# A change to a kernel

A Trainium2 kernel in Tile. Each change is traced through the code before it is run; then its result is given, and at the end why.

## The kernel

This version passes the check below. Lines that stand in the diff are not repeated here, as marked.

~~~python
from contextlib import ExitStack
import concourse.bass as bass
import concourse.tile as tile
from concourse import mybir
from concourse.masks import make_identity
from concourse._compat import with_exitstack
F32 = mybir.dt.float32
F32R = mybir.dt.float32r
BF16 = mybir.dt.bfloat16
I32 = mybir.dt.int32
U8 = mybir.dt.uint8
AF = mybir.ActivationFunctionType
ALU = mybir.AluOpType
AX = mybir.AxisListType
PSUM = bass.MemoryType.PSUM
# ... lines 16 to 22 stand in the diff
    ctx: ExitStack,
    tc: tile.TileContext,
    x: bass.AP,
    enc: bass.AP,
    mask: bass.AP,
    Wq: bass.AP,
    bq: bass.AP,
    Wk: bass.AP,
    bk: bass.AP,
    Wv: bass.AP,
    bv: bass.AP,
    Wo: bass.AP,
    bo: bass.AP,
    W_cross: bass.AP,
    shift_weights: bass.AP,
    gate: bass.AP,
    xWq: bass.AP,
    xWk: bass.AP,
    xWv: bass.AP,
    xWo: bass.AP,
    w_gate: bass.AP,
    w_up: bass.AP,
    w_down: bass.AP,
    out: bass.AP,
):
    nc = tc.nc
    B, S, D = x.shape
    S2 = enc.shape[1]
    H = gate.shape[0]
    HD = D // H
    MS = shift_weights.shape[1]
    HID = w_gate.shape[0]
    NC = D // P
    NG = H // 4
    NHP = H // 2
    NT = S // P
    CH = 512
    NQ = S // CH
    QT = CH // P
    NH = HID // P
    HPC = P // HD
    NA = HPC // 2
    SCALE = HD ** (-0.5)
# ... lines 66 to 71 stand in the diff
    def pair():
        return pp.tile([P, 2, CH], F32, tag="pair", name="pair")
    def single():
# ... lines 75 to 85 stand in the diff
    for half in range(2):
        for r in range(2):
            rows = slice(64 * r, 64 * r + 64)
            nc.gpsimd.memset(id2[rows, half], 1.0)
            nc.gpsimd.affine_select(
                out=id2[rows, half], in_=id2[rows, half], compare_op=ALU.is_equal,
                fill=0.0, base=64 * half, pattern=[[-1, P]], channel_multiplier=1,
            )
            for m, sgn in ((cm_qk, 1), (cm_kq, -1)):
                nc.gpsimd.memset(m[rows, half], 0.0)
                nc.gpsimd.affine_select(
                    out=m[rows, half], in_=m[rows, half], compare_op=ALU.is_ge,
# ... lines 98 to 105 stand in the diff
    nc.gpsimd.memset(blk, 1.0)
    for sgn, base in ((1, 0), (-1, HD - 1)):
        nc.gpsimd.affine_select(
            out=blk, in_=blk, compare_op=ALU.is_ge, fill=0.0, base=base,
            pattern=[[-HD * sgn, HPC]], channel_multiplier=sgn,
        )
    mpad = const.tile([P, QT, P], F32, name="mpad")
# ... lines 113 to 133 stand in the diff
    nc.scalar.dma_start(bv_b, bv.partition_broadcast(P))
    bqp = const.tile([P, NC], F32, name="bqp")
    bkp = const.tile([P, NC], F32, name="bkp")
    wqT = const.tile([P, NC, D], F32, name="wqT")
    wkT = const.tile([P, NC, D], F32, name="wkT")
    wvT = const.tile([P, NC, D], F32, name="wvT")
# ... lines 140 to 147 stand in the diff
    wdT = const.tile([P, NH, D], F32, name="wdT")
    xpool = ctx.enter_context(tc.tile_pool(name="xpool", bufs=2))
    def load_x(b):
        xt = xpool.tile([P, NT, D], F32, tag="x", name=f"x{b}")
        for n in range(NQ):
            nc.sync.dma_start(
                xt[:, n * QT : (n + 1) * QT, :],
                x[b, n * CH : (n + 1) * CH, :].rearrange("(t p) d -> p t d", p=P),
            )
        return xt
    x_next = load_x(0)
    stage_cm = tc.tile_pool(name="stage", bufs=1)
    stage = stage_cm.__enter__()
    def rows_in(src, n, dt, tag, eng):
# ... lines 162 to 167 stand in the diff
    wo_n = rows_in(Wo, NC, F32, "wo_n", nc.scalar)
    gt = stage.tile([P, NC], F32, name="gt")
    sw = stage.tile([P, NC, MS], F32, name="sw")
    wc = stage.tile([P, NC, HD], F32, name="wc")
    bqn = stage.tile([P, NC], F32, name="bqn")
    bkn = stage.tile([P, NC], F32, name="bkn")
    nc.scalar.dma_start(wc, W_cross.rearrange("(c h) f g -> (h f) c g", c=NC))
    with nc.allow_non_contiguous_dma(reason="small vectors, once"):
        nc.scalar.dma_start(bqn, bq.rearrange("(c p) -> p c", p=P))
        nc.sync.dma_start(bkn, bk.rearrange("(c p) -> p c", p=P))
        for c in range(NC):
            hs = slice(c * HPC, (c + 1) * HPC)
            nc.scalar.dma_start(
                gt[:, c : c + 1],
                gate[hs].unsqueeze(1).unsqueeze(2).to_broadcast([HPC, HD, 1]),
            )
            nc.sync.dma_start(
                sw[:, c, :],
                shift_weights[hs].unsqueeze(1).to_broadcast([HPC, HD, MS]),
            )
    gs = stage.tile([P, NC], F32, name="gs")
    nc.scalar.activation(gs, gt, AF.Sigmoid)
    g1 = stage.tile([P, NC], F32, name="g1")
    nc.vector.tensor_scalar(g1, gs, -1.0, 1.0, ALU.mult, ALU.add)
    bd = stage.tile([P, NC, P], F32, name="bd")
    for c in range(NC):
        mm = stage.tile([P, HPC, HD], F32, tag="mm", name="mm", bufs=2)
        for h in range(HPC):
            tz = stage.tile([P, HD, MS], F32, tag="tz", name="tz", bufs=2)
            nc.vector.tensor_copy(tz, sw[:, c, :].unsqueeze(1).to_broadcast([P, HD, MS]))
            nc.gpsimd.affine_select(
                out=tz, in_=tz, compare_op=ALU.is_equal, fill=0.0, base=-HD * h,
                pattern=[[-1, HD], [1, MS]], channel_multiplier=1,
            )
            nc.vector.tensor_reduce(mm[:, h, :], tz, AX.X, ALU.add)
        nc.vector.tensor_scalar(mm, mm, g1[:, c : c + 1], None, ALU.mult)
        wg_ = stage.tile([P, HD], F32, tag="wg_", name="wg_", bufs=2)
        nc.vector.tensor_scalar(wg_, wc[:, c, :], gs[:, c : c + 1], None, ALU.mult)
        nc.vector.tensor_tensor(
            mm, mm, wg_.unsqueeze(1).to_broadcast([P, HPC, HD]), ALU.add
        )
        nc.vector.tensor_scalar(mm, mm, SCALE, None, ALU.mult)
        nc.vector.tensor_tensor(
            mm, mm, blk.unsqueeze(2).to_broadcast([P, HPC, HD]), ALU.mult
        )
        nc.vector.tensor_copy(
            bd[:, c, :].rearrange("p (j f a) -> p j f a", j=2, f=HD),
            mm.rearrange("p (a j) f -> p j f a", j=2),
        )
    for ec in range(NC):
        t = single()
        for c in range(NC):
            nc.tensor.matmul(
                t[:, c * P : (c + 1) * P],
                wq_n[:, c, ec * P : (ec + 1) * P],
                bd[:, c, :],
                start=True, stop=True,
            )
        nc.vector.tensor_copy(wqT[:, ec, :], t[:, :D])
    t = single()
    for c in range(NC):
        nc.tensor.matmul(
            t[:, c : c + 1], bd[:, c, :], bqn[:, c : c + 1], start=True, stop=True
        )
    nc.vector.tensor_copy(bqp, t[:, :NC])
    t = single()
    nc.tensor.matmul(t[:, :NC], perm, bkn, start=True, stop=True)
    nc.vector.tensor_copy(bkp, t[:, :NC])
    def transposed(src, n, put):
        for fc in range(src.shape[2] // P):
            t = pair().rearrange("p a b -> p (a b)")
            for i in range(n):
                nc.tensor.transpose(
                    t[:, i * P : (i + 1) * P], src[:, i, fc * P : (fc + 1) * P], ident
                )
            put(fc, t[:, : n * P])
    def put_k(fc, t):
        for c in range(NC):
            nc.vector.tensor_copy(
                wkT[:, fc, c * P : (c + 1) * P].rearrange("p (j f a) -> p j f a", j=2, f=HD),
                t[:, c * P : (c + 1) * P].rearrange("p (a j f) -> p j f a", j=2, f=HD),
            )
    transposed(wk_n, NC, put_k)
    transposed(wv_n, NC, lambda fc, t: nc.vector.tensor_copy(wvT[:, fc, :], t))
    transposed(wo_n, NC, lambda fc, t: nc.vector.tensor_copy(woT[:, fc, :], t))
    stage_cm.__exit__(None, None, None)
    qk = ctx.enter_context(tc.tile_pool(name="qk", bufs=2))
    w4 = ctx.enter_context(tc.tile_pool(name="w4", bufs=4))
    wes = ctx.enter_context(tc.tile_pool(name="wes", bufs=6))
    wk2 = ctx.enter_context(tc.tile_pool(name="wk2", bufs=2))
    wk3 = ctx.enter_context(tc.tile_pool(name="wk3", bufs=2))
# ... lines 259 to 271 stand in the diff
        nc.sync.dma_start(en, enc.rearrange("b s d -> s b d"))
        enT = wes.tile([P, 2, CH], F32, tag="es", name="enT")[:, :, :SB]
        for c in range(NC):
            t = single()
            for b in range(B):
                nc.tensor.transpose(
                    t[:, b * S2 : (b + 1) * S2],
                    en[:, b, c * P : (c + 1) * P],
# ... lines 280 to 293 stand in the diff
            for c in range(NC):
                nc.tensor.matmul(
                    t[:S2, :D], enT[:, c, b * S2 : (b + 1) * S2], raw[1][:, c, :],
                    start=(c == 0), stop=(c == NC - 1),
                )
            nc.vector.tensor_copy(
                v2[:, b, : H * V1].rearrange("p (h w) -> p h w", w=V1)[:, :, 0:HD],
                t[:S2, :D].rearrange("p (h w) -> p h w", w=HD),
            )
        for w, wT in ((w_gate, wgT), (w_up, wuT), (w_down, wdT)):
            n_all, f = w.shape[0] // P, w.shape[1]
            step = max(1, 1024 // f)
            for n0 in range(0, n_all, step):
                n = min(step, n_all - n0)
                rows = w[n0 * P : (n0 + n) * P, :].rearrange("(n p) f -> p n f", p=P)
                wi = wide([P, n, f], "wi", I32)
                nc.sync.dma_start(wi, rows)
                wf = wide([P, n, f], "wf")
                nc.vector.tensor_scalar(wf, wi, 1.0 / 127.0, None, ALU.mult)
                transposed(
                    wf, n,
                    lambda fc, t, wT=wT, n0=n0, n=n: nc.vector.tensor_copy(
# ... lines 316 to 322 stand in the diff
            nc.vector.bn_stats(st[:, i, :], xt[:, n * QT + i, :])
            nc.vector.bn_aggr(mv[:, i, :], st[:, i, :])
        ve = small.tile([P, QT], F32, tag="ve", name="ve")
# ... lines 326 to 345 stand in the diff
        def rest(nat, g):
            t = single()
            for i in range(QT):
                nc.tensor.transpose(
                    t[:, i * P : (i + 1) * P], aS[:, i * P : (i + 1) * P], ident
                )
            tv = t.rearrange("p (i j w) -> p i j w", j=4, w=W)
            rd = small.tile([P, QT, 4], F32, tag="rd", name="rd")
            nc.vector.reciprocal(rd, tv[:, :, :, HD])
            nc.vector.tensor_tensor(
                nat[:, :, g * 4 * HD : (g + 1) * 4 * HD].rearrange(
                    "p i (j w) -> p i j w", w=HD
                ),
                tv[:, :, :, 0:HD],
                rd.unsqueeze(3).to_broadcast([P, QT, 4, HD]),
                ALU.mult,
# ... lines 362 to 375 stand in the diff
            for c in range(NC):
                nc.tensor.matmul(
                    t[:, i, :], aT[:, c, i * P : (i + 1) * P], w[:, c, :],
                    start=(c == 0), stop=(c == NC - 1),
# ... lines 380 to 403 stand in the diff
        for w, bias, order, name in (
# ... lines 405 to 417 stand in the diff
        for i in range(QT):
            for c in range(NC):
                nc.tensor.matmul(
                    t[:, i, :], xnT[:, c, i * P : (i + 1) * P], wvT[:, c, :],
                    start=(c == 0), stop=(c == NC - 1),
                )
        for i in range(QT):
            nc.vector.tensor_tensor(
                vs[:, i, : H * V1].rearrange("p (h w) -> p h w", w=V1)[:, :, 0:HD],
                t[:, i, :].rearrange("p (h w) -> p h w", w=HD),
                bv_b.rearrange("p (h w) -> p h w", w=HD),
                ALU.add,
            )
        xs = xt[:, n * QT : (n + 1) * QT, :]
        nc.gpsimd.tensor_tensor(
            xs, xs, bo_b.unsqueeze(1).to_broadcast([P, QT, D]), ALU.add
        )
        return (*got, vs)
    def self_attention(xt):
        qkv = [project(xt, n) for n in range(NQ)]
        steps = [(n, g) for n in range(NQ) for g in range(NG)]
        shifts = {}
        def maxima(n, g):
            q = qkv[n][0]
            nk = n + 1
            mt = small.tile([P, QT, 2, 2, nk], F32, tag="mt", name="mt")
            for i in range(QT):
                for kc in range(nk):
                    k = qkv[kc][1]
                    w = CH if kc < n else (i + 1) * P
                    for p in range(2):
                        hp = 2 * g + p
                        t = pair()
                        for j in range(2):
                            r = slice(64 * j, 64 * j + 64)
                            nc.tensor.matmul(
                                t[:, j, :w], q[r, hp, i * P : (i + 1) * P], k[r, hp, :w],
                                start=True, stop=True,
                            )
                        if kc == n:
                            for half in range(2):
                                for j in range(2):
                                    r = slice(64 * j, 64 * j + 64)
                                    nc.tensor.matmul(
                                        t[:, j, w - P : w], id2[r, half], cm_qk[r, half],
                                        start=False, stop=True, skip_group_check=True,
                                    )
                        nc.vector.tensor_reduce(mt[:, i, :, p, kc], t[:, :, :w], AX.X, ALU.max)
                        yield
            mv = mt.rearrange("q i j p k -> q (i j) p k")
            dst = mpad.rearrange("q i (j r) -> q (i j) r", j=2)[:, :, 0:4].rearrange(
                "q m (p d) -> q m p d", d=2
            )
            sh = [P, QT * 2, 2, 2]
            if nk == 1:
                nc.vector.tensor_copy(dst, mv[:, :, :, 0].unsqueeze(3).to_broadcast(sh))
            else:
                nc.vector.tensor_tensor(
                    dst, mv[:, :, :, 0].unsqueeze(3).to_broadcast(sh),
                    mv[:, :, :, 1].unsqueeze(3).to_broadcast(sh), ALU.max,
                )
            yield
            t = single()
            for i in range(QT):
# ... lines 482 to 488 stand in the diff
            shifts[n, g] = ms
            yield
        def all_maxima():
            for n, g in steps:
                yield from maxima(n, g)
        ahead = all_maxima()
        lag = []
        tails = []
        def pull(count):
            for _ in range(count):
                next(ahead, None)
        def weigh_older(keep):
            while len(lag) > keep:
                lag.pop(0)()
        def advance():
            for tail in list(tails):
                if next(tail, tails) is tails:
                    tails.remove(tail)
        def tail(acc, n, g, nat):
            rest = normalise(acc[0])
            yield
            rest(nat, g)
            if g == NG - 1:
                yield
                yield from out_proj(nat, woT, xt, n)
        def attend(n, g, nat):
            q = qkv[n][0]
            ms = shifts.pop((n, g))
            acc = []
            nk = (n + 1) * QT
            for kb in range(nk):
                kc, ki = divmod(kb, QT)
                k, vs = qkv[kc][1], qkv[kc][2]
                lo = max(kb - n * QT, 0) * P
                both = []
                for p in range(2):
                    hp = 2 * g + p
                    t = pair()
                    for j in range(2):
                        r = slice(64 * j, 64 * j + 64)
                        nc.tensor.matmul(
                            t[:, j, lo:], k[r, hp, ki * P : (ki + 1) * P], q[r, hp, lo:],
                            start=True, stop=False,
                        )
                    for j in range(2):
                        r = slice(64 * j, 64 * j + 64)
                        nc.tensor.matmul(
                            t[:, j, lo:], sel[r, p, :], ms[r, lo:], start=False, stop=True
                        )
                    if kb >= n * QT:
                        for half in range(2):
                            for j in range(2):
                                r = slice(64 * j, 64 * j + 64)
                                nc.tensor.matmul(
                                    t[:, j, lo : lo + P], id2[r, half], cm_kq[r, half],
                                    start=False, stop=True, skip_group_check=True,
                                )
                    es = wes.tile([P, 2, CH], F32, tag="es", name="es")
                    nc.scalar.activation(es[:, :, lo:], t[:, :, lo:], AF.Exp)
                    both.append(es)
                pull(1)
                def weigh(kb=kb, ki=ki, lo=lo, both=both, vs=vs):
                    if not acc:
                        acc.append(single())
                    for jj in range(4):
                        h = 4 * g + jj
                        nc.tensor.matmul(
                            acc[0][W * jj : W * (jj + 1), lo:],
                            vs[:, ki, V1 * h : V1 * h + W], both[jj // 2][:, jj % 2, lo:],
                            start=(kb == 0), stop=(kb == nk - 1),
                        )
                lag.append(weigh)
                weigh_older(1)
                advance()
                pull(1)
            pull(2)
            tails.append(tail(acc, n, g, nat))
        pull(2 * 4 + 2)
        nat = None
        for n, g in steps:
            if g == 0:
                nat = wide([P, QT, D], "nat")
            while (n, g) not in shifts:
                pull(1)
            attend(n, g, nat)
# ... lines 574 to 582 stand in the diff
                nc.tensor.matmul(
# ... lines 584 to 639 stand in the diff
        for hc in range(NH):
            if hc % 2 == 0:
                hT.append(wes.tile([P, 2, CH], F32, tag="es", name="hT"))
            t = pair()
            for k, w in enumerate((wgT, wuT)):
                for c in range(NC):
                    nc.tensor.matmul(
                        t[:, k, :], w[:, c, hc * P : (hc + 1) * P], xnT[:, c, :],
                        start=(c == 0), stop=(c == NC - 1),
                    )
            h = hT[hc // 2][:, hc % 2, :]
            nc.scalar.activation(h, t[:, 0, :], AF.Silu)
            nc.vector.tensor_tensor(h, h, t[:, 1, :], ALU.mult)
        t = pair().rearrange("p a (i d) -> p (a i) d", d=D)
        for i in range(QT):
            for hc in range(NH):
                nc.tensor.matmul(
                    t[:, i, :], hT[hc // 2][:, hc % 2, i * P : (i + 1) * P], wdT[:, hc, :],
                    start=(hc == 0), stop=(hc == NH - 1),
                )
        xs = xt[:, n * QT : (n + 1) * QT, :]
        nc.vector.tensor_tensor(xs, t, xs, ALU.add)
        nc.sync.dma_start(
            out[b, n * CH : (n + 1) * CH, :].rearrange("(t p) d -> p t d", p=P), xs
# ... lines 664 to 684 stand in the diff
    "x", "ctx_1024", "mask_BxSxS2_bk1",
    "L0_attn_Wq", "L0_attn_bq", "L0_attn_Wk", "L0_attn_bk", "L0_attn_Wv", "L0_attn_bv",
    "L0_attn_Wo", "L0_attn_bo", "L0_attn_W_cross", "L0_attn_shift_weights", "L0_attn_gate",
    "L0_xattn_Wq", "L0_xattn_Wk", "L0_xattn_Wv", "L0_xattn_Wo",
    "L0_ffn_w_gate", "L0_ffn_w_up", "L0_ffn_w_down",
]
_OUT = ((4, 1024, 256), "float32")
def kernel(**inputs):
    import numpy as _np
    import concourse.bacc as _bacc
    import concourse.tile as _tile
    from concourse import mybir as _mybir
    from concourse.bass_utils import run_bass_kernel_spmd as _run
    nc = _bacc.Bacc("TRN2", target_bir_lowering=False, num_devices=1)
    arrays, args = {}, []
    for name in _INS:
        a = _np.ascontiguousarray(inputs[name])
        arrays[f"in_{name}_dram"] = a
        args.append(nc.dram_tensor(f"in_{name}_dram", a.shape, _mybir.dt.from_np(a.dtype), kind="ExternalInput").ap())
    shape, dtype = _OUT
    args.append(nc.dram_tensor("out_dram", shape, _mybir.dt.from_np(_np.dtype(dtype)), kind="ExternalOutput").ap())
    with _tile.TileContext(nc) as tc:
        tile_decoder_layer(tc, *args)
    r = _run(nc, [arrays], core_ids=[0])
    return r.results[0]["out_dram"]
~~~

## The check

Each version is built for the chip and then run in the instruction-level simulator with its race detector on. The run must end, and the outputs must be finite and agree with the reference within bounds. A version can fail by a data race, a semaphore race, a deadlock, NaN or inf, wrong values, a read of memory that it has not written, or a refusal by the build. The simulator fills memory that was never written with NaN and refuses most reads of bytes that still belong to an earlier tile. Tile gives a tile its slot at its first write; tiles of one tag take their slots in the order in which the code first writes them, while other ready work may be reordered; a deadlock over slots is found when the kernel is built.

## Change 1, to the kernel above

~~~diff
--- before.py
+++ after.py
@@ -16,7 +16,7 @@
 ENG = mybir.EngineType
 P = 128
 CAUSAL = -1.0e30
-NEG = -1000000000.0
+OFF = 2.0**100
 EPS = 1e-05
 @with_exitstack
 def tile_decoder_layer(
@@ -66,6 +66,9 @@
     W = 32
     V1 = HD + 1
     SB = B * S2
+    S2P = S2 + S2 % 2
+    MA = 48
+    MB = S2 - MA
     const = ctx.enter_context(tc.tile_pool(name="const", bufs=1))
     pp = ctx.enter_context(tc.tile_pool(name="pp", bufs=3, space=PSUM))
     ps = ctx.enter_context(tc.tile_pool(name="ps", bufs=2, space=PSUM))
@@ -75,11 +78,8 @@
         return ps.tile([P, CH], F32, tag="single", name="single")
     ident = const.tile([P, P], F32, name="ident")
     make_identity(nc, ident)
-    perm = const.tile([P, P], F32, name="perm")
-    nc.vector.tensor_copy(
-        perm.rearrange("p (j f a) -> p j f a", j=2, f=HD),
-        ident.rearrange("p (a j f) -> p j f a", j=2, f=HD),
-    )
+    idb = const.tile([P, P], BF16, name="idb")
+    nc.vector.tensor_copy(idb, ident)
     id2 = const.tile([P, 2, P], BF16, name="id2")
     cm_qk = const.tile([P, 2, P], BF16, name="cm_qk")
     cm_kq = const.tile([P, 2, P], BF16, name="cm_kq")
@@ -98,8 +98,6 @@
                     fill=CAUSAL, base=64 * half * sgn, pattern=[[-sgn, P]],
                     channel_multiplier=sgn,
                 )
-    neg_c = const.tile([P, 1], F32, name="neg_c")
-    nc.vector.memset(neg_c, NEG)
     mhalf = const.tile([P, NT], F32, name="mhalf")
     nc.vector.memset(mhalf, -0.5)
     blk = const.tile([P, HPC], F32, name="blk")
@@ -113,21 +111,9 @@
     nc.gpsimd.memset(mpad, 0.0)
     odd = const.tile([P, 1], F32, name="odd")
     nc.gpsimd.memset(odd, 0.0)
-    sel_f = const.tile([P, 2, P], F32, name="sel_f")
-    nc.gpsimd.memset(sel_f, 0.0)
-    for p in range(2):
-        for j in range(2):
-            for d, v in ((0, 1.0), (1, -1.0)):
-                nc.gpsimd.affine_select(
-                    out=sel_f[:, p], in_=sel_f[:, p], compare_op=ALU.not_equal, fill=v,
-                    base=-(64 * j + 2 * p + d), pattern=[[0, P]], channel_multiplier=1,
-                )
-            nc.gpsimd.affine_select(
-                out=odd, in_=odd, compare_op=ALU.not_equal, fill=1.0,
-                base=-(64 * j + 2 * p + 1), pattern=[[0, 1]], channel_multiplier=1,
-            )
-    sel = const.tile([P, 2, P], F32R, name="sel")
-    nc.vector.tensor_copy(sel, sel_f)
+    sel = const.tile([P, NHP, P], F32R, name="sel")
+    selB = const.tile([P, P], F32R, name="selB")
+    k2s = const.tile([P, NHP * S2P + P - S2P], F32R, name="k2s")
     bo_b = const.tile([P, D], F32, name="bo_b")
     nc.scalar.dma_start(bo_b, bo.partition_broadcast(P))
     bv_b = const.tile([P, D], F32, name="bv_b")
@@ -140,8 +126,6 @@
     woT = const.tile([P, NC, D], F32, name="woT")
     xwq = const.tile([P, NC, D], F32, name="xwq")
     xwo = const.tile([P, NC, D], F32, name="xwo")
-    k2T = const.tile([P, NC, SB], F32, name="k2T")
-    k2d = const.tile([P, NC, HPC, S2], F32, name="k2d")
     v2 = const.tile([S2, B, H * V1 + W - V1], F32, name="v2")
     wgT = const.tile([P, NC, HID], F32, name="wgT")
     wuT = const.tile([P, NC, HID], F32, name="wuT")
@@ -162,6 +146,38 @@
         t = stage.tile([P, n, src.shape[1]], dt, tag=tag, name=tag)
         eng.dma_start(t, src.rearrange("(n p) f -> p n f", p=P))
         return t
+    sel_f = stage.tile([P, NHP, P], F32, name="sel_f")
+    nc.gpsimd.memset(sel_f, 0.0)
+    selB_f = stage.tile([P, P], F32, name="selB_f")
+    nc.gpsimd.memset(selB_f, 0.0)
+    for j in range(2):
+        for k in range(NHP):
+            nc.gpsimd.affine_select(
+                out=sel_f[:, k, :MA], in_=sel_f[:, k, :MA], compare_op=ALU.not_equal,
+                fill=1.0, base=-(64 * j + 2 * NHP), pattern=[[-1, MA]], channel_multiplier=1,
+            )
+            for d, v in ((0, 1.0), (1, -1.0)):
+                nc.gpsimd.affine_select(
+                    out=sel_f[:, k], in_=sel_f[:, k], compare_op=ALU.not_equal, fill=v,
+                    base=-(64 * j + 2 * k + d), pattern=[[0, P]], channel_multiplier=1,
+                )
+            nc.gpsimd.affine_select(
+                out=odd, in_=odd, compare_op=ALU.not_equal, fill=1.0,
+                base=-(64 * j + 2 * k + 1), pattern=[[0, 1]], channel_multiplier=1,
+            )
+        nc.gpsimd.affine_select(
+            out=selB_f[:, MA:S2], in_=selB_f[:, MA:S2], compare_op=ALU.not_equal, fill=1.0,
+            base=-64 * j, pattern=[[-1, MB]], channel_multiplier=1,
+        )
+    nc.vector.tensor_copy(sel, sel_f)
+    nc.vector.tensor_copy(selB, selB_f)
+    nc.vector.tensor_copy(k2s, sel_f[:, 0, 0:1].to_broadcast(k2s.shape))
+    nc.vector.tensor_scalar(k2s, k2s.bitcast(F32), 0.0, None, ALU.mult)
+    perm = stage.tile([P, P], F32, name="perm")
+    nc.vector.tensor_copy(
+        perm.rearrange("p (j f a) -> p j f a", j=2, f=HD),
+        ident.rearrange("p (a j f) -> p j f a", j=2, f=HD),
+    )
     wq_n = rows_in(Wq, NC, F32, "wq_n", nc.sync)
     wk_n = rows_in(Wk, NC, F32, "wk_n", nc.scalar)
     wv_n = rows_in(Wv, NC, F32, "wv_n", nc.sync)
@@ -259,13 +275,28 @@
     small = ctx.enter_context(tc.tile_pool(name="small", bufs=4))
     def wide(shape, name, dt=F32):
         return w4.tile(shape, dt, tag="w4", name=name)
+    dram = ctx.enter_context(
+        tc.tile_pool(name="dram", bufs=1, space=bass.MemoryType.DRAM)
+    )
+    k2_dram = dram.tile([2, P, NC, SB], F32, name="k2_dram")
+    def reorder(dst, src):
+        for c in range(NC):
+            for k in range(NC):
+                nc.gpsimd.tensor_copy(
+                    dst[:, c, k * P : (k + 1) * P].rearrange("p (j f a) -> p j f a", j=2, f=HD),
+                    src[:, c, k * P : (k + 1) * P].rearrange("p (a j f) -> p j f a", j=2, f=HD),
+                )
     def late_weights():
         raw = []
         for k, w in enumerate((xWk, xWv)):
             r = wide([P, NC, D], "raw")
             nc.sync.dma_start(r, w.rearrange("(n p) f -> p n f", p=P))
             raw.append(r)
-        nc.sync.dma_start(xwq, xWq.rearrange("(n p) f -> p n f", p=P))
+        r = wide([P, NC, D], "raw")
+        nc.sync.dma_start(r, xWq.rearrange("(n p) f -> p n f", p=P))
+        reorder(xwq, r)
+        xwk = wide([P, NC, D], "xwk")
+        reorder(xwk, raw[0])
         nc.sync.dma_start(xwo, xWo.rearrange("(n p) f -> p n f", p=P))
         en = wes.tile([P, 2, CH], F32, tag="es", name="en").rearrange("p a b -> p (a b)")
         en = en.rearrange("p (b d) -> p b d", d=D)[:S2, :B, :]
@@ -280,14 +311,21 @@
                     ident[:S2, :S2],
                 )
             nc.vector.tensor_copy(enT[:, c, :], t[:, :SB])
+        hi = wes.tile([P, 2, CH], F32R, tag="es", name="khi")[:, :, :SB]
+        lo = wes.tile([P, 2, CH], F32R, tag="es", name="klo")[:, :, :SB]
         for k in range(NC):
             t = single()
             for c in range(NC):
                 nc.tensor.matmul(
-                    t[:, :SB], raw[0][:, c, k * P : (k + 1) * P], enT[:, c, :],
-                    start=(c == 0), stop=(c == NC - 1),
-                )
-            nc.vector.tensor_copy(k2T[:, k, :], t[:, :SB])
+                    t[:, :SB],
+                    xwk[:, c, k * P : (k + 1) * P], enT[:, c, :], start=(c == 0), stop=(c == NC - 1),
+                )
+            nc.scalar.copy(hi[:, k, :], t[:, :SB])
+            nc.vector.tensor_tensor(
+                lo[:, k, :], t[:, :SB], hi[:, k, :].bitcast(F32), ALU.subtract
+            )
+        nc.sync.dma_start(k2_dram[0], hi.bitcast(F32))
+        nc.sync.dma_start(k2_dram[1], lo.bitcast(F32))
         nc.gpsimd.memset(v2, 1.0)
         for b in range(B):
             t = single()
@@ -316,7 +354,7 @@
                         wT[:, fc, n0 * P : (n0 + n) * P], t
                     ),
                 )
-    def layer_norm_T(xt, n):
+    def layer_norm(xt, n, keep=None):
         st = small.tile([P, QT, nc.vector.BN_STATS_DIM], F32, tag="st", name="st")
         mv = small.tile([P, QT, nc.vector.BN_AGGR_DIM], F32, tag="mv", name="mv")
         for i in range(QT):
@@ -326,20 +364,27 @@
         nc.vector.tensor_scalar(ve, mv[:, :, 1], EPS, None, ALU.add)
         rs = small.tile([P, QT], F32, tag="rs", name="rs")
         nc.gpsimd.tensor_tensor(rs, ve, mhalf[:, :QT], ALU.pow)
+        if keep is not None:
+            nc.gpsimd.tensor_tensor(rs, rs, keep, ALU.mult)
+        xn = wide([P, QT, D], "xn")
+        for i in range(QT):
+            nc.vector.tensor_scalar(
+                xn[:, i, :], xt[:, n * QT + i, :], mv[:, i, 0:1], rs[:, i : i + 1],
+                ALU.subtract, ALU.mult,
+            )
+        return xn
+    def transpose_rows(xn):
         t = pair()
         for i in range(QT):
-            xn = wk3.tile([P, D], F32, tag="xn", name="xn")
-            nc.vector.tensor_scalar(
-                xn, xt[:, n * QT + i, :], mv[:, i, 0:1], rs[:, i : i + 1],
-                ALU.subtract, ALU.mult,
-            )
             for c in range(NC):
                 nc.tensor.transpose(
-                    t[:, c, i * P : (i + 1) * P], xn[:, c * P : (c + 1) * P], ident
+                    t[:, c, i * P : (i + 1) * P], xn[:, i, c * P : (c + 1) * P], ident
                 )
         xnT = wide([P, NC, CH], "xnT")
         nc.scalar.copy(xnT, t)
         return xnT
+    def layer_norm_T(xt, n):
+        return transpose_rows(layer_norm(xt, n))
     def normalise(acc):
         aS = wk2.tile([P, CH], F32, tag="aS", name="aS")
         nc.scalar.copy(aS, acc)
@@ -362,14 +407,7 @@
             )
         return rest
     def out_proj(nat, w, xt, n):
-        t = pair()
-        for i in range(QT):
-            for c in range(NC):
-                nc.tensor.transpose(
-                    t[:, c, i * P : (i + 1) * P], nat[:, i, c * P : (c + 1) * P], ident
-                )
-        aT = wide([P, NC, CH], "aT")
-        nc.scalar.copy(aT, t)
+        aT = transpose_rows(nat)
         yield
         t = pair().rearrange("p a (i d) -> p (a i) d", d=D)
         for i in range(QT):
@@ -380,24 +418,21 @@
                 )
         xs = xt[:, n * QT : (n + 1) * QT, :]
         nc.vector.tensor_tensor(xs, t, xs, ALU.add)
-    def spread(t, bias, order, name):
-        y = wide([P, NC, CH], "y")
-        for c in range(NC):
-            nc.scalar.activation(y[:, c, :], t[:, c, :], AF.Identity, bias=bias[:, c : c + 1])
-        hi = wk2.tile([P, NC, CH], F32R, tag="hi", name="hi", bufs=1)
-        nc.vector.tensor_copy(hi, y)
-        lo = wk2.tile([P, NC, CH], F32R, tag="lo", name="lo", bufs=1)
-        nc.gpsimd.tensor_tensor(lo, y, hi.bitcast(F32), ALU.subtract)
-        o = qk.tile([P, NHP, CH], F32R, tag=name, name=name)
+    def spread(t, c, o, order, scale=1.0, bias=0.0):
+        hi = wk2.tile([P, CH], F32R, tag="hi", name="hi")
+        nc.scalar.activation(hi, t, AF.Identity, bias=bias, scale=scale)
+        lo = wk2.tile([P, CH], F32R, tag="lo", name="lo")
+        if scale == 1.0:
+            nc.vector.scalar_tensor_tensor(lo, t, bias, hi.bitcast(F32), ALU.add, ALU.subtract)
+        else:
+            nc.vector.scalar_tensor_tensor(lo, t, scale, hi.bitcast(F32), ALU.mult, ALU.subtract)
         for r, part in ((0, hi), (1, lo)):
-            for c in range(NC):
-                for k in [k for k in range(4) if order[k] == r]:
-                    for j in range(2):
-                        nc.sync.dma_start(
-                            o[64 * j + HD * k : 64 * j + HD * (k + 1), NA * c : NA * (c + 1), :].bitcast(F32),
-                            part[64 * j : 64 * (j + 1), c, :].bitcast(F32),
-                        )
-        return o
+            for k in [k for k in range(4) if order[k] == r]:
+                for j in range(2):
+                    nc.sync.dma_start(
+                        o[64 * j + HD * k : 64 * j + HD * (k + 1), NA * c : NA * (c + 1), :].bitcast(F32),
+                        part[64 * j : 64 * (j + 1), :].bitcast(F32),
+                    )
     def project(xt, n):
         xnT = layer_norm_T(xt, n)
         got = []
@@ -405,13 +440,15 @@
             (wqT, bqp, (0, 0, 1, 1), "q"), (wkT, bkp, (0, 1, 0, 1), "k"),
         ):
             t = pair()
+            o = qk.tile([P, NHP, CH], F32R, tag=name, name=name)
             for k in range(NC):
                 for c in range(NC):
                     nc.tensor.matmul(
                         t[:, k, :], w[:, c, k * P : (k + 1) * P], xnT[:, c, :],
                         start=(c == 0), stop=(c == NC - 1),
                     )
-            got.append(spread(t, bias, order, name))
+                spread(t[:, k, :], k, o, order, bias=bias[:, k : k + 1])
+            got.append(o)
         vs = qk.tile([P, QT, H * V1 + W - V1], F32, tag="v", name="vs")
         nc.gpsimd.memset(vs, 1.0)
         t = pair().rearrange("p a (i d) -> p (a i) d", d=D)
@@ -482,7 +519,7 @@
                 nc.tensor.transpose(t[:, i * P : (i + 1) * P], mpad[:, i, :], ident)
             mh = wk2.tile([P, CH], F32R, tag="mh", name="mh", bufs=1)
             nc.scalar.copy(mh, t)
-            ms = wk2.tile([P, CH], F32R, tag="ms", name="ms")
+            ms = wk2.tile([P, CH], F32R, tag="ms", name="ms", bufs=4)
             nc.vector.scalar_tensor_tensor(
                 ms, t, odd, mh.bitcast(F32), ALU.mult, ALU.subtract
             )
@@ -574,9 +611,55 @@
         weigh_older(0)
         while tails:
             advance()
-    def cross_attention(b, xt, mk, n):
-        xnT = layer_norm_T(xt, n)
-        q2 = wide([P, NC, CH], "q2")
+    def mix(streams):
+        live = [[s, 0.0, 0.0] for s in streams]
+        now = 0.0
+        while live:
+            s = min(live, key=lambda s: (max(s[2], now), s[1]))
+            now = max(now, s[2])
+            step = next(s[0], None)
+            if step is None:
+                live.remove(s)
+                continue
+            now += step[0]
+            s[1] += step[0]
+            s[2] = now + step[1]
+    def mask_tiles(b):
+        mk = xpool.tile([P, NT, S2], U8, tag="mk", name="mk", bufs=1)
+        nc.sync.dma_start(mk, mask[b].rearrange("(t p) s -> p t s", p=P))
+        keep = xpool.tile([P, NT], F32, tag="keep", name="keep", bufs=1)
+        nc.vector.tensor_reduce(keep, mk, AX.X, ALU.min)
+        nc.vector.tensor_scalar(keep, keep, -1.0, 1.0, ALU.mult, ALU.add)
+        mneg = xpool.tile([P, NT, S2P], BF16, tag="mneg", name="mneg", bufs=1)
+        nc.gpsimd.memset(mneg, 0.0)
+        nc.vector.tensor_scalar(mneg[:, :, :S2], mk, -OFF, None, ALU.mult)
+        return mk, keep, mneg
+    def load_keys(b):
+        for c in range(NC):
+            for k, r in enumerate((0, 1, 0, 1)):
+                for j in range(2):
+                    nc.sync.dma_start(
+                        k2s[64 * j + HD * k : 64 * j + HD * (k + 1), : NHP * S2P].rearrange(
+                            "f (h s) -> f h s", s=S2P
+                        )[:, NA * c : NA * (c + 1), :S2].bitcast(F32),
+                        k2_dram[r, 64 * j : 64 * (j + 1), c, b * S2 : (b + 1) * S2].rearrange(
+                            "(f a) s -> f a s", a=NA
+                        ),
+                    )
+    def cross_attention(b, xt, masks, n):
+        mk, keep, mneg = masks
+        it = slice(n * QT, (n + 1) * QT)
+        xn = layer_norm(xt, n, keep[:, it])
+        yield 0.0, 2.0
+        xnT = transpose_rows(xn)
+        xpad = wk2.tile([P, QT, P], F32, tag="xpad", name="xpad")
+        nc.gpsimd.memset(xpad, 0.0)
+        for j in range(2):
+            nc.vector.tensor_scalar(
+                xpad[:, :, 64 * j : 64 * j + MB], mk[:, it, MA:], -OFF, None, ALU.mult
+            )
+        yield 1.0, 2.0
+        q = qk.tile([P, NHP, CH], F32R, tag="q", name="q2")
         t = pair()
         for k in range(NC):
             for c in range(NC):
@@ -584,56 +667,100 @@
                     t[:, k, :], xwq[:, c, k * P : (k + 1) * P], xnT[:, c, :],
                     start=(c == 0), stop=(c == NC - 1),
                 )
-        nc.scalar.activation(q2, t, AF.Copy, scale=SCALE)
-        nat = wide([P, QT, D], "nat")
-        for gp in range(NG // 2):
-            pT = [
-                wes.tile([P, 2, CH], F32, tag="es", name="pT")[:S2] for _ in range(4)
-            ]
+            spread(t[:, k, :], k, q, (0, 0, 1, 1), scale=SCALE)
+            yield 1.7, 0.0
+        def transposed_pad():
+            t = single()
             for i in range(QT):
+                nc.tensor.transpose(t[:, i * P : (i + 1) * P], xpad[:, i, :], ident)
+            return t
+        t = transposed_pad()
+        mB = wk2.tile([P, CH], F32R, tag="ms", name="mB", bufs=4)
+        nc.scalar.copy(mB, t)
+        for j in range(2):
+            nc.vector.tensor_scalar(
+                xpad[:, :, 64 * j + 2 * NHP : 64 * j + 64], mk[:, it, :MA], OFF, None, ALU.mult
+            )
+        yield 0.5, 5.0
+        mt = small.tile([P, QT, 2, NHP], F32, tag="mx", name="mx", bufs=2)
+        for g in range(NG):
+            for i2 in range(0, QT, 2):
                 t = pair()
-                for k in range(2):
+                tv = t[:, :, : 4 * S2P].rearrange("q j (i p s) -> q j i p s", p=2, s=S2P)
+                for j in range(2):
                     nc.tensor.matmul(
-                        t[:, k, : 4 * S2], q2[:, gp, i * P : (i + 1) * P],
-                        k2d[:, gp, 4 * k : 4 * k + 4].rearrange("p j k -> p (j k)"),
+                        tv[:, j], idb,
+                        mneg[:, n * QT + i2 : n * QT + i2 + 2, :].unsqueeze(2).to_broadcast(
+                            [P, 2, 2, S2P]
+                        ),
                         start=True, stop=True,
                     )
-                sc = t[:, :, : 4 * S2].rearrange("p k (j s) -> p k j s", s=S2)
-                for k in range(2):
-                    nc.vector.copy_predicated(
-                        sc[:, k], mk[:, n * QT + i, :].unsqueeze(1).to_broadcast([P, 4, S2]),
-                        neg_c.unsqueeze(2).to_broadcast([P, 4, S2]),
+                for p in range(2):
+                    hp = 2 * g + p
+                    for i in range(2):
+                        for j in range(2):
+                            r = slice(64 * j, 64 * j + 64)
+                            nc.tensor.matmul(
+                                tv[:, j, i, p, :],
+                                q[r, hp, (i2 + i) * P : (i2 + i + 1) * P],
+                                k2s[r, hp * S2P : (hp + 1) * S2P],
+                                start=False, stop=True, skip_group_check=True,
+                            )
+                for i in range(2):
+                    nc.vector.tensor_reduce(
+                        mt[:, i2 + i, :, 2 * g : 2 * g + 2], tv[:, :, i, :, :S2], AX.X, ALU.max
                     )
-                mx = small.tile([P, 2, 4], F32, tag="mx", name="mx")
-                nc.vector.tensor_reduce(mx, sc, AX.X, ALU.max)
-                pr = wk2.tile([P, 2, 4, S2], F32, tag="pr", name="pr")
-                nc.vector.tensor_tensor(
-                    pr, sc, mx.unsqueeze(3).to_broadcast([P, 2, 4, S2]), ALU.subtract
-                )
-                nc.scalar.activation(pr, pr, AF.Exp)
-                t = pair().rearrange("p a (j q) -> p a j q", q=P)
-                for k in range(2):
-                    for j in range(4):
-                        nc.tensor.transpose(t[:S2, k, j, :], pr[:, k, j, :], ident)
-                for k in range(2):
-                    for jp in range(2):
-                        nc.scalar.copy(
-                            pT[2 * k + jp][:, :, i * P : (i + 1) * P],
-                            t[:S2, k, 2 * jp : 2 * jp + 2, :],
-                        )
-            for k in range(2):
-                g = 2 * gp + k
+                yield 0.6, 0.0
+        for j in range(2):
+            nc.vector.tensor_copy(
+                xpad[:, :, 64 * j : 64 * j + 2 * NHP].rearrange("q i (h d) -> q i h d", d=2),
+                mt[:, :, j, :].unsqueeze(3).to_broadcast([P, QT, NHP, 2]),
+            )
+        yield 0.0, 2.0
+        t = transposed_pad()
+        mh = wk2.tile([P, CH], F32R, tag="mh", name="mh", bufs=1)
+        nc.scalar.copy(mh, t)
+        ms = wk2.tile([P, CH], F32R, tag="ms", name="ms", bufs=4)
+        nc.vector.scalar_tensor_tensor(ms, t, odd, mh.bitcast(F32), ALU.mult, ALU.subtract)
+        yield 0.5, 2.5
+        nat = wide([P, QT, D], "nat")
+        back = None
+        for g in range(NG + 2):
+            both = []
+            if g < NG:
+                for p in range(2):
+                    hp = 2 * g + p
+                    t = pair()
+                    for lhs, rhs, first, last in (
+                        (k2s[:, hp * S2P : hp * S2P + P], q[:, hp, :], True, False),
+                        (sel[:, hp, :], ms, False, False),
+                        (selB, mB, False, True),
+                    ):
+                        for j in range(2):
+                            r = slice(64 * j, 64 * j + 64)
+                            nc.tensor.matmul(t[:, j, :], lhs[r], rhs[r], start=first, stop=last)
+                    es = wes.tile([P, 2, CH], F32, tag="es", name="es")
+                    nc.scalar.activation(es[:S2], t[:S2], AF.Exp)
+                    both.append(es)
+                    yield 0.8, 0.0
+            if g > 1:
+                rest(nat, g - 2)
+                yield 0.5, 0.0
+            if back:
                 acc = single()
-                for j in range(4):
-                    h = 4 * g + j
+                for jj in range(4):
+                    h = 4 * (g - 1) + jj
                     nc.tensor.matmul(
-                        acc[W * j : W * (j + 1), :], v2[:, b, V1 * h : V1 * h + W],
-                        pT[2 * k + j // 2][:, j % 2, :],
+                        acc[W * jj : W * (jj + 1), :], v2[:, b, V1 * h : V1 * h + W],
+                        back[jj // 2][:S2, jj % 2, :],
                         start=True, stop=True,
                     )
-                normalise(acc)(nat, g)
+                rest = normalise(acc)
+                yield 1.0, 0.0
+            back = both
+        yield 0.0, 1.5
         for _ in out_proj(nat, xwo, xt, n):
-            pass
+            yield 1.0, 2.0
     def ffn(b, xt, n):
         xnT = layer_norm_T(xt, n)
         hT = []
@@ -664,21 +791,16 @@
         )
     for b in range(B):
         xt = x_next
-        mk = xpool.tile([P, NT, S2], U8, tag="mk", name=f"mk{b}")
-        nc.sync.dma_start(mk, mask[b].rearrange("(t p) s -> p t s", p=P))
+        masks = mask_tiles(b)
         if b + 1 < B:
             x_next = load_x(b + 1)
         with tc.manual_schedule(engines={ENG.PE}):
             self_attention(xt)
         if b == 0:
             late_weights()
-        for c in range(NC):
-            nc.gpsimd.tensor_tensor(
-                k2d[:, c], k2T[:, c, b * S2 : (b + 1) * S2].unsqueeze(1).to_broadcast([P, HPC, S2]),
-                blk.unsqueeze(2).to_broadcast([P, HPC, S2]), ALU.mult,
-            )
-        for n in range(NQ):
-            cross_attention(b, xt, mk, n)
+        load_keys(b)
+        with tc.manual_schedule(engines={ENG.PE}):
+            mix([cross_attention(b, xt, masks, n) for n in range(NQ)])
         for n in range(NQ):
             ffn(b, xt, n)
 _INS = [
~~~

### Trace

1. The hunks, in order.
- Constants: `NEG` becomes `OFF = 2.0**100`; `S2P`, `MA = 48`, `MB` are new.
- Const pool: `idb`, `sel` with NHP slices, `selB`, `k2s` come in; `perm` and `sel_f` move to `stage`; `k2T`, `k2d`, `neg_c` go.
- `k2_dram`, `reorder`, and `late_weights` with `xwk`, `khi`, `klo` (tags w4, es).
- `layer_norm`/`transpose_rows` split; `xn` moves to tag w4.
- `spread` works per chunk from PSUM, tags hi, lo; `ms` gets 4 slots.
- `mix`, `mask_tiles`, `load_keys`, and `cross_attention` as a generator; main loop with PE in code order.

2. Shapes. Output is (4, 1024, 256), so B=4, D=256, NC=2, NQ=2, QT=4. Four blocks of HD fill 64 partitions, so HD=16, H=16, NHP=8, NG=4, HPC=8, NA=4. S2 is not printed. `single()[:, :SB]` bounds it at 128, and MB must fit the 64-column half. Taking S2=77 gives S2P=78, MB=29.

3. Are the selectors right? `base=-(64 * j + 2 * NHP), pattern=[[-1, MA]]` puts 1 at row 64j+16+m, column m, for m 0 to 47. The pair `(0, 1.0), (1, -1.0)` fills rows 64j+2k and 64j+2k+1. For k=7 those are 14 and 15, below 16, so no overlap. `selB_f` has 1 at row 64j+c, column 48+c. Self-attention reads `sel[r, p, :]`, p=0,1; its rows 16 onward now hold ones, but `ms` there comes from `mpad`, zero outside the first four columns of each half. Nothing extra is added.

4. Who writes `k2s` before it is read? `tensor_copy(k2s, sel_f...)` covers all 8·78+50=674 columns, then a multiply by 0.0. `load_keys` overwrites `[:, 4c:4c+4, :77]`. The stationary slice for hp=7 is 546 to 674, exactly the end. Columns past 77 hold zero or the next head's finite keys, and only `t[:S2]` is read. Source `(f a) s -> f a s` is [16,4,77], matching the destination. `k2_dram` is a pool tile whose two writes precede, so Tile orders its reads.

5. Head order. `reorder` maps (a j f) to (j f a), so row 64j+4f+a of chunk c is head 8c+2a+j, pair hp=4c+a. PV uses h=4(g-1)+jj with `back[jj // 2][..., jj % 2]`, i.e. 2hp+j. It agrees. Orders (0,0,1,1) and (0,1,0,1) give all four hi/lo products.

6. Mask arithmetic. `mB` holds −2^100 at row 64j+m for key 48+m. `xpad` columns 16 to 63 then become +2^100 for keys 0 to 47, and columns 0 to 15 become maxima; stale columns 16 to 28 are all overwritten. `ms = t*odd - mh`: even rows −hi, odd rows lo (selected with −1), mask rows −2^100. A masked key goes to about −2^100 and its exp to 0. Fully masked row: `keep`=0 makes q zero, the max is −2^100, and +2^100−2^100=0 on every key, hence uniform weights. Keys from 48 on reach 2^100 before `selB` returns them to 0. No inf.

7. Max scores in PSUM. `idb` with `start=True` writes all 312 columns of bank j, setting their bits; the K=64 matmuls then add with `start=False` and `skip_group_check=True`. The Trainium skill's PSUM page says a matmul without first_mm adds where the bit is set. Can different row tiles collide? j=0 and j=1 write separate banks. The K=128 identity shares rows with either half, so it is not a disjoint row tile running beside it. The skill's tensor page states that matmuls complete in program order. N=78 is even, and offsets are multiples of 78. Some doubt stays about the mixed tile heights, but no printed line makes a conflict.

8. Deadlock over `es` (6 slots)? Two streams each keep `back` and `both`, eight tiles. Running `mix`: totals stay equal, so steps alternate A, B. The es order is A0p0, B0p0, A0p1, B0p1, A1p0, B1p0 (six), then A1p1 and B1p1, then A's PV0. The seventh and eighth Exp wait for slots, holding two of three pairs. PE still reaches PV0 of A, which needs only a `single` and reads es 1 and 3; those free and the Exps go. In the middle trip, es 11 and 12 wait likewise; `rest` of A and B use singles drained by VectorE, then PV1 of A frees 5 and 7. The last trips, `g=4` and `g=5`, allocate none. It does not stick.

9. Other tags. w4 (4): xnA, xnB, xnTA, xnTB, natA, natB, then two transposed outputs; each earlier tile is finished by prior PE steps. `ms` (4): mB A/B, ms A/B, four exactly. `xpad` and `aS` (2): one per stream. q (2): one per stream. `mh` (1) is consumed within the step. Pairs: two held during the q projection, the third free. `mk` bufs=1 waits only for the previous batch's cross attention.

10. `late_weights`: raw, raw, raw, xwk fill w4; wi waits for raw[0] or r, which `reorder` finishes. en, enT, khi, klo take four es slots.

11. `rest`: first defined at g=1, first called at g=2 with group 0; g=5 emits group 3. `back=[]` at g=5 skips PV. Sound.

12. Operands. `lo` subtracts an SBUF tile from one PSUM input, legal for VectorE. GpSimd touches only SBUF in `reorder`, `memset` and the `keep` product. `spread` with scale 0.25 computes hi and lo from the same product. ACT and VectorE reads of one bank are serialised by Tile.

13. Space: const loses about 9.9 KB and gains 7.6; `pr` (4.9) and `xn` (2) go; `ms` and `xpad` add 8. Growth is about nil.

14. Forecast: no fault was met. The riskiest new access is the eighth live `es` tile, closed by PV0 needing only `acc = single()`; the mixed-height matmuls come next.

Verdict before the run: it passes the check (chance of passing: 77 in 100).

### Result

The version passed the check. It also gave the right result on a Trainium2 chip.

## Why change 1 passed

A near version failed with a data race:

~~~text
PsumBankConflict: PSUM bank conflict (core 0): PE WRITE(pair_722) and the earlier PE WRITE(pair_722) both use PSUM bank 0, partitions 0-31, and nothing orders them: the earlier instruction is PE instruction #71 and engine PE is only synchronized with PE instructions through #57. PSUM collision: two Tensor Engine matmuls from different row tiles (stationary operands at SBUF partitions 0 and 64, tiling mode 64x128) write the same PSUM bank quadrant (partitions 0-127 and 0-127) without ordering. The PE array runs different row tiles of one tiling mode concurrently; on trn2 this is NRT error 1004 (PSUM_COLLISION) at 4 or more fp32 columns per matmul and silently wrong sums at 1-2 columns.
[cut]
~~~

From that version to this one (the hunks that bear on the fault; 2 others are left out):

~~~diff
--- before.py
+++ after.py
@@ -81,18 +81,21 @@
     idb = const.tile([P, P], BF16, name="idb")
     nc.vector.tensor_copy(idb, ident)
-    cm_qk = const.tile([P, P], BF16, name="cm_qk")
-    cm_kq = const.tile([P, P], BF16, name="cm_kq")
-    for m, sgn in ((cm_qk, 1), (cm_kq, -1)):
-        nc.gpsimd.memset(m, 0.0)
-        nc.gpsimd.affine_select(
-            out=m, in_=m, compare_op=ALU.is_ge, fill=CAUSAL, base=0, pattern=[[-sgn, P]],
-            channel_multiplier=sgn,
-        )
-    def add_rows(t, m):
-        for turn in range(2):
-            for j in range(2):
-                r = slice(64 * (j ^ turn), 64 * (j ^ turn) + 64)
-                nc.tensor.matmul(
-                    t(j), idb[r, :], m(r), start=False, stop=True, skip_group_check=True
+    id2 = const.tile([P, 2, P], BF16, name="id2")
+    cm_qk = const.tile([P, 2, P], BF16, name="cm_qk")
+    cm_kq = const.tile([P, 2, P], BF16, name="cm_kq")
+    for half in range(2):
+        for r in range(2):
+            rows = slice(64 * r, 64 * r + 64)
+            nc.gpsimd.memset(id2[rows, half], 1.0)
+            nc.gpsimd.affine_select(
+                out=id2[rows, half], in_=id2[rows, half], compare_op=ALU.is_equal,
+                fill=0.0, base=64 * half, pattern=[[-1, P]], channel_multiplier=1,
+            )
+            for m, sgn in ((cm_qk, 1), (cm_kq, -1)):
+                nc.gpsimd.memset(m[rows, half], 0.0)
+                nc.gpsimd.affine_select(
+                    out=m[rows, half], in_=m[rows, half], compare_op=ALU.is_ge,
+                    fill=CAUSAL, base=64 * half * sgn, pattern=[[-sgn, P]],
+                    channel_multiplier=sgn,
                 )
     mhalf = const.tile([P, NT], F32, name="mhalf")
@@ -491,5 +493,11 @@
                             )
                         if kc == n:
-                            add_rows(lambda j: t[:, j, w - P : w], lambda r: cm_qk[r, :])
+                            for half in range(2):
+                                for j in range(2):
+                                    r = slice(64 * j, 64 * j + 64)
+                                    nc.tensor.matmul(
+                                        t[:, j, w - P : w], id2[r, half], cm_qk[r, half],
+                                        start=False, stop=True, skip_group_check=True,
+                                    )
                         nc.vector.tensor_reduce(mt[:, i, :, p, kc], t[:, :, :w], AX.X, ALU.max)
                         yield
@@ -566,5 +574,11 @@
                         )
                     if kb >= n * QT:
-                        add_rows(lambda j: t[:, j, lo : lo + P], lambda r: cm_kq[r, :])
+                        for half in range(2):
+                            for j in range(2):
+                                r = slice(64 * j, 64 * j + 64)
+                                nc.tensor.matmul(
+                                    t[:, j, lo : lo + P], id2[r, half], cm_kq[r, half],
+                                    start=False, stop=True, skip_group_check=True,
+                                )
                     es = wes.tile([P, 2, CH], F32, tag="es", name="es")
                     nc.scalar.activation(es[:, :, lo:], t[:, :, lo:], AF.Exp)
@@ -674,20 +689,22 @@
                 tv = t[:, :, : 4 * S2P].rearrange("q j (i p s) -> q j i p s", p=2, s=S2P)
                 for j in range(2):
-                    for p in range(2):
-                        r = slice(64 * j, 64 * j + 64)
-                        for i in range(2):
-                            hp = 2 * g + p
+                    nc.tensor.matmul(
+                        tv[:, j], idb,
+                        mneg[:, n * QT + i2 : n * QT + i2 + 2, :].unsqueeze(2).to_broadcast(
+                            [P, 2, 2, S2P]
+                        ),
+                        start=True, stop=True,
+                    )
+                for p in range(2):
+                    hp = 2 * g + p
+                    for i in range(2):
+                        for j in range(2):
+                            r = slice(64 * j, 64 * j + 64)
                             nc.tensor.matmul(
                                 tv[:, j, i, p, :],
                                 q[r, hp, (i2 + i) * P : (i2 + i + 1) * P],
                                 k2s[r, hp * S2P : (hp + 1) * S2P],
-                                start=(p == 0 and i == 0), stop=False, skip_group_check=True,
+                                start=False, stop=True, skip_group_check=True,
                             )
-                add_rows(
-                    lambda j: tv[:, j],
-                    lambda r: mneg[r, n * QT + i2 : n * QT + i2 + 2, :].unsqueeze(2).to_broadcast(
-                        [64, 2, 2, S2P]
-                    ),
-                )
                 for i in range(2):
                     nc.vector.tensor_reduce(
~~~

The places at stake are the three mask additions, in `maxima`, `attend` and `cross_attention`, where matmuls of two row halves write one PSUM tile. The rule comes from the message and from the Trainium skill's PSUM page: two TensorE writes from different row tiles of one tiling mode must not meet in one bank and quadrant unordered.

In the passing version the mask enters bank j through `tv[:, j], idb`, one matmul over all 128 rows. After it, `r = slice(64 * j, 64 * j + 64)` ties bank j to half j, so each 64-row tile writes only its own bank. The causal mask keeps the same tie with `id2[r, half], cm_qk[r, half]` and `cm_kq[r, half]`: `id2` carries both column halves of the identity on each row half, so the second half of the mask needs no second row tile.

The near version's `add_rows` used `64 * (j ^ turn)`: on turn 1, bank 0 got rows 64 to 127 after rows 0 to 63 had written it. The message shows that: stationary operands at partitions 0 and 64, mode 64x128, bank 0. All three call sites share the pattern; the message does not name which one held `pair_722`. The identity's 128-row matmul against the 64-row ones is a different tiling mode; the simulator accepted it, and the chip run gave right results.

The trace in hindsight. The forecast was right. Step 7 decided it: j=0 and j=1 write separate banks from fixed halves. Step 8's count holds: PV0 of stream A reads es 1 and 3, which are its own p=0 and p=1 tiles. Step 13's "const loses about 9.9 KB and gains 7.6" is right at S2=77, but S2 is not printed. S2=77 in step 2 was a guess. The result settles the mixed-height doubt of step 7 and the slot risk that step 14 names.

To carry over. When matmuls on 64-row halves accumulate into shared PSUM tiles, list for each bank which row half writes it, and check that both halves never write one bank unordered.
